# A change to a kernel

A Trainium2 kernel in raw Bass. Each change is traced through the code before it is run; then its result is given, and at the end why.

## The inputs

From the reference program:

~~~python
kernel_name = 'mk_xattn_ffn_d1_seqx_r8_f685d3'
~~~

The reference program's inputs, by name, type and shape:

~~~text
x: float32 [4, 256, 256]
ctx_512: float32 [4, 256, 64]
L0_xattn_Wq: float32 [64, 64]
L0_xattn_Wk: float32 [64, 64]
L0_xattn_gamma_raw: float32 []
L0_ffn_gate_w: float32 [8, 256]
L0_ffn_w1: float32 [8, 128, 256]
L0_ffn_w2: float32 [8, 256, 128]
L0_ffn_w3: float32 [8, 128, 256]
L0_ffn_ws1: float32 [128, 256]
L0_ffn_ws2: float32 [256, 128]
L0_ffn_ws3: float32 [128, 256]
~~~

## The kernel

This version passes the check below. Parts that the changes do not touch are left out, as marked.

~~~python
import concourse.bass as bass
from concourse import mybir
from contextlib import ExitStack
F32 = mybir.dt.float32
F32R = mybir.dt.float32r
ALU = mybir.AluOpType
ACT = mybir.ActivationFunctionType
P = 128
B = 4
N = 256
D = 256
DC = 64
HEADS = 4
T = N // P
KD = D // P
E = 8
INTER = 128
TOPK = int(N * 0.3)
SIM_SCALE = 1.0 / (float(DC // HEADS) ** 0.5 * HEADS)
LOWEST = -3.0e38
ROUNDS = (TOPK + 7) // 8
KTH = (TOPK - 1) % 8
WINDOW = 24
AIM = TOPK - WINDOW // 2 - 1
FIRST_PIVOT = 0.6
DENSITY = 118.0
FILL = 6
SLOTS = 1 + E // 2
def experts_of(slot):
    return [0] if slot == 0 else [2 * slot - 1, 2 * slot]
def attention_ffn(nc, x, ctxT, wqkT, gamma, gateT, w1t, w3t, w2t, ws1t, ws3t, ws2t, out):
    es = ExitStack()
    with es:
        def sb(name, shape, dt=F32):
            return es.enter_context(nc.sbuf_tensor(name, shape, dt))
        def pb(name):
            return es.enter_context(nc.psum_tensor(name, [P, 512], F32))
        def sem(name):
            return es.enter_context(nc.semaphore(name))
# ... lines 40 to 116 left out
        prod = sb("prod", [P, 512])
        gc = [sb(f"gc{i}", [P, 512]) for i in range(2)]
# ... lines 119 to 125 left out
        ps_c = pb("ps_c")
# ... lines 127 to 140 left out
        above_ready = sem("above_ready")
        gamma_tanh = sem("gamma_tanh")
        gamma_ready = sem("gamma_ready")
        gate_hi = sem("gate_hi")
        gate_ready = sem("gate_ready")
        w_hi = sem("w_hi")
        w_lo0 = sem("w_lo0")
        w_lo = sem("w_lo")
        qk_ready = sem("qk_ready")
        qk_copied = sem("qk_copied")
        sim_ready = sem("sim_ready")
        sim_copied = sem("sim_copied")
        tanh_ready = sem("tanh_ready")
        sig_ready = sem("sig_ready")
        stats0_ready = sem("stats0_ready")
# ... lines 156 to 172 left out
        zhi_ready = sem("zhi_ready")
        zlo_ready = sem("zlo_ready")
        logits_ready = sem("logits_ready")
        lgd_ready = sem("lgd_ready")
# ... lines 177 to 179 left out
        combT_copied = sem("combT_copied")
# ... lines 181 to 183 left out
        prod_ready = sem("prod_ready")
        spread_ready = sem("spread_ready")
        gc_ready = sem("gc_ready")
        ghi_ready = sem("ghi_ready")
        glo_ready = sem("glo_ready")
# ... lines 189 to 194 left out
        def _(sp):
            sp.dma_start(wqk_sb[:, :, :], wqkT).then_inc(ctx0_in, 16)
            sp.dma_start(ctx_sb[:, 0:N], ctxT[:, 0:N]).then_inc(ctx0_in, 16)
            sp.dma_start(x_sb[:, 0, :, :], x[0].rearrange("(t p) d -> p t d", p=P)).then_inc(x_in[0], 16)
            sp.dma_start(up_raw[:, 0, 0, :, :], ws1t).then_inc(w_in[0], 16)
            sp.dma_start(up_raw[:, 0, 1, :, :], ws3t).then_inc(w_in[0], 16)
            sp.dma_start(dn_raw[:, 0, :], ws2t).then_inc(w_in[0], 16)
            for s in range(1, SLOTS):
                e = 2 * s - 2
                sp.dma_start(up_raw[:, 1 + e:3 + e, 0, :, :], w1t[:, e:e + 2, :, :]).then_inc(w_in[s], 16)
                sp.dma_start(up_raw[:, 1 + e:3 + e, 1, :, :], w3t[:, e:e + 2, :, :]).then_inc(w_in[s], 16)
                sp.dma_start(dn_raw[:, 1 + e:3 + e, :], w2t[:, e:e + 2, :]).then_inc(w_in[s], 16)
                if s == 1:
                    sp.dma_start(ctx_sb[:, N:], ctxT[:, N:]).then_inc(ctx_in, 16)
            for b in range(1, B):
                sp.dma_start(x_sb[:, b, :, :], x[b].rearrange("(t p) d -> p t d", p=P)).then_inc(x_in[b], 16)
            for b in range(B):
                sp.wait_ge(fin_ready, b + 1)
                sp.dma_start(out[b].rearrange("(t p) d -> p t d", p=P), fin[b][:, :, :]).then_inc(out_done, 16)
            sp.wait_ge(out_done, 16 * B)
        @block.gpsimd
        def _(pool):
            done = [0]
            def link(ins):
                done[0] += 1
                ins.then_inc(pool_self, 1)
                pool.wait_ge(pool_self, done[0])
            def lower_parts(s):
                a, z_ = 2 * s - 1, 2 * s + 1
                pool.wait_ge(w_hi, 2 * s + 1)
                nc.gpsimd.tensor_tensor(up_lo[:, a:z_], up_raw[:, a:z_], up_hi[:, a:z_].bitcast(F32),
                                        ALU.subtract).then_inc(w_lo, 1)
                pool.wait_ge(w_hi, 2 * s + 2)
                nc.gpsimd.tensor_tensor(dn_lo[:, a:z_], dn_raw[:, a:z_], dn_hi[:, a:z_].bitcast(F32),
                                        ALU.subtract).then_inc(w_lo, 1)
            def norm1(b):
                pool.wait_ge(stats1_ready, b + 1)
                link(nc.gpsimd.tensor_scalar(var1[:, :], mv1[:, :, 1], 1e-5, None, ALU.add))
                link(nc.gpsimd.tensor_tensor(rs1[:, :], var1[:, :], minus_half[:, :], ALU.pow))
                if b == 0:
                    pool.wait_ge(gamma_ready, 1)
                link(nc.gpsimd.tensor_scalar(c1[:, :], rs1[:, :], g_rest[:, 0:1], None, ALU.mult))
                nc.gpsimd.tensor_scalar(sc1[:, :], c1[:, :], 1.0, None, ALU.add)
                link(nc.gpsimd.tensor_tensor(mc1[:, :], mv1[:, :, 0], c1[:, :], ALU.mult))
                link(nc.gpsimd.tensor_scalar(bi1[:, :], mc1[:, :], -1.0, None, ALU.mult))
                for t in range(T):
                    last = nc.gpsimd.tensor_scalar(ln1[:, t, :], x_sb[:, b, t, :], sc1[:, t:t + 1],
                                                   bi1[:, t:t + 1], ALU.mult, ALU.add)
                last.then_inc(norm1_done, 1)
            def deviation(b):
                pool.wait_ge(stats0_ready, b + 1)
                link(nc.gpsimd.tensor_tensor(dev[:, :], mv0[:, :, 1], plus_half[:, :], ALU.pow))
                nc.gpsimd.tensor_scalar(step[:, :], dev[:, :], 1.0 / DENSITY, None, ALU.mult).then_inc(step_ready, 1)
            def sigmoid(b):
                pool.wait_ge(tanh_ready, b + 1)
                nc.gpsimd.tensor_scalar(sig[b % 2][:, :, :], sig[b % 2][:, :, :], g_quarter[:, 0:1], g_quarter[:, 0:1],
                                        ALU.mult, ALU.add).then_inc(sig_ready, 1)
            def add_masked(b):
                pool.wait_ge(norm1_done, b + 1)
                pool.wait_ge(masked_ready, T * (b + 1))
                nc.gpsimd.tensor_tensor(base[:, :, :], ln1[:, :, :], masked[:, :, :],
                                        ALU.add).then_inc(base_ready, 1)
            def norm2(b):
                pool.wait_ge(stats2_ready, b + 1)
                link(nc.gpsimd.tensor_scalar(var2[:, :], mv2[:, :, 1], 1e-5, None, ALU.add))
                nc.gpsimd.tensor_tensor(rs2[:, :], var2[:, :], minus_half[:, :], ALU.pow).then_inc(rs2_ready, 1)
            def exps(b):
                pool.wait_ge(lgd_ready, b + 1)
                nc.gpsimd.tensor_tensor(ex[:, :, :], euler[:, :, :], lgd[:, :, :], ALU.pow).then_inc(exp_ready, 1)
            def low_g(b, s):
                i = SLOTS * b + s
                w = N * len(experts_of(s))
                pool.wait_ge(ghi_ready, i + 1)
                nc.gpsimd.tensor_tensor(g_lo[i % 3][:, :w], gc[i % 2][:, :w], g_hi[i % 3][:, :w].bitcast(F32),
                                        ALU.subtract).then_inc(glo_ready, 1)
            nc.gpsimd.memset(plus_half[:, :], 0.5)
            nc.gpsimd.memset(minus_half[:, :], -0.5)
# ... lines 272 to 286 left out
                if half == 0:
                    link(last)
            last.then_inc(pick_ready, 1)
            deviation(0)
            norm1(0)
            sigmoid(0)
            lower_parts(1)
            add_masked(0)
            deviation(1)
            norm2(0)
            sigmoid(1)
            norm1(1)
            exps(0)
            lower_parts(2)
            for b in range(B):
                low_g(b, 0)
                if b == 0:
                    lower_parts(3)
                low_g(b, 1)
                if b + 1 < B:
                    add_masked(b + 1)
                if b == 0:
                    lower_parts(4)
                low_g(b, 2)
                if b + 1 < B:
                    norm2(b + 1)
                if b + 2 < B:
                    deviation(b + 2)
                low_g(b, 3)
                if b + 2 < B:
                    sigmoid(b + 2)
                if b + 1 < B:
                    exps(b + 1)
                    low_g(b, 4)
                if b + 2 < B:
                    norm1(b + 2)
        @block.scalar
        def _(act):
            nc.scalar.preload_act_table(ACT.Silu)
            act.dma_start(gamma_sb[:, :], gamma.partition_broadcast(P)).then_inc(gamma_in, 16)
            act.dma_start(gate_sb[:, :, :], gateT).then_inc(gate_in, 16)
            def upper_parts(s):
                ps = experts_of(s)
                a, z_ = ps[0], ps[-1] + 1
                act.wait_ge(w_in[s], 48)
                nc.scalar.activation(up_hi[:, a:z_], up_raw[:, a:z_], ACT.Copy).then_inc(w_hi, 1)
                nc.scalar.activation(dn_hi[:, a:z_], dn_raw[:, a:z_], ACT.Copy).then_inc(w_hi, 1)
            def copy_qk(b):
                act.wait_ge(qk_ready, b + 1)
                for a in range(2):
                    nc.scalar.activation(qkT[:, a, :], ps_b[a * DC:(a + 1) * DC, 0:N], ACT.Copy)\
                        .then_inc(qk_copied, 1)
            def copy_scores(b):
                v = ps_b[:, :].rearrange("p (t n) -> p t n", t=T)
                if b >= 2:
                    act.wait_ge(masked_ready, T * (b - 1))
                for t in range(T):
                    act.wait_ge(sim_ready, b + 1)
                    nc.scalar.activation(scores[b % 2][:, t, :], v[:, t, :], ACT.Copy).then_inc(sim_copied, 1)
                nc.scalar.activation(sig[b % 2][:, :, :], v, ACT.Tanh, scale=SIM_SCALE / 2).then_inc(tanh_ready, 1)
            def high_z(b):
                act.wait_ge(zT_ready, b + 1)
                if b >= 2:
                    act.wait_ge(u_ready, SLOTS * (b - 1))
                nc.scalar.activation(z_hi[b % 2][:, :, :], ps_b[:, :].rearrange("p (k n) -> p k n", k=KD),
                                     ACT.Copy).then_inc(zhi_ready, 1)
            def copy_logits(b):
                act.wait_ge(lgT_ready, b + 1)
                nc.scalar.activation(lgT[:, :], ps_a[0:2 * E, 0:N], ACT.Copy).then_inc(lgT_copied, 1)
            def copy_combT(b):
                act.wait_ge(combT_ready, b + 1)
                if b >= 1:
                    act.wait_ge(spread_ready, 4 * b)
                nc.scalar.activation(combT[:, :], ps_a[0:2 * E, 0:N], ACT.Copy).then_inc(combT_copied, 1)
            def silu(b, s):
                i = SLOTS * b + s
                w = N * len(experts_of(s))
                act.wait_ge(h_ready, i + 1)
                if i >= 2:
                    act.wait_ge(prod_ready, i - 1)
                nc.scalar.activation(sil[i % 2][:, :w], ps_h[i % 2][:, :w], ACT.Silu).then_inc(silu_ready, 1)
            def high_g(b, s):
                i = SLOTS * b + s
                w = N * len(experts_of(s))
                if s == 0:
                    act.wait_ge(prod_ready, i + 1)
                else:
                    act.wait_ge(gc_ready, 4 * b + s)
                if i >= 3:
                    act.wait_ge(down_done, i - 2)
                nc.scalar.activation(g_hi[i % 3][:, :w], gc[i % 2][:, :w], ACT.Copy).then_inc(ghi_ready, 1)
            copy_qk(0)
            copy_scores(0)
# ... lines 380 to 383 left out
            upper_parts(1)
            copy_scores(1)
            act.wait_ge(gate_in, 16)
            nc.scalar.activation(gate_r[:, :, 0, :], gate_sb[:, :, :], ACT.Copy).then_inc(gate_hi, 1)
            upper_parts(2)
            act.wait_ge(pick_ready, 1)
            nc.scalar.activation(pick_r[:, :, :], pick[:, :, :], ACT.Copy).then_inc(pick_rounded, 1)
            upper_parts(3)
            upper_parts(4)
            high_z(0)
            copy_logits(0)
            for b in range(B):
                silu(b, 0)
                high_g(b, 0)
                if b + 2 < B:
                    copy_qk(b + 2)
                silu(b, 1)
                copy_combT(b)
                high_g(b, 1)
                if b + 2 < B:
                    copy_scores(b + 2)
                silu(b, 2)
                high_g(b, 2)
                silu(b, 3)
                if b + 1 < B:
                    high_z(b + 1)
                high_g(b, 3)
                if b + 1 < B:
                    copy_logits(b + 1)
                silu(b, 4)
                high_g(b, 4)
        @block.vector
        def _(dve):
            done = [0]
            near_mark = [0] * T
            def link(ins):
                done[0] += 1
                ins.then_inc(dve_self, 1)
                dve.wait_ge(dve_self, done[0])
            def stats(src, st, mv, ready):
                for t in range(T):
                    last = nc.vector.bn_stats(st[:, t, :], src[:, t, :])
                link(last)
                for t in range(T):
                    last = nc.vector.bn_aggr(mv[:, t, :], st[:, t, :])
                last.then_inc(ready, 1)
            def norm1(b):
                dve.wait_ge(x_in[b], 16)
                if b >= 1:
                    dve.wait_ge(norm1_done, b)
                stats(x_sb[:, b], st1, mv1, stats1_ready)
            def above_pivot(b, n):
                for t in range(T):
                    last = nc.vector.tensor_scalar(over[:, t, :], scores[b % 2][:, t, :], pivot[n][:, t:t + 1], 0.0,
                                                   ALU.is_gt, ALU.add, accum_out=count[:, t:t + 1])
                return last
            def score_stats(b):
                for t in range(T):
                    dve.wait_ge(sim_copied, T * b + t + 1)
                    last = nc.vector.bn_stats(st0[:, t, :], scores[b % 2][:, t, :])
                link(last)
                for t in range(T):
                    last = nc.vector.bn_aggr(mv0[:, t, :], st0[:, t, :])
                last.then_inc(stats0_ready, 1)
            def find_pivot(b):
                dve.wait_ge(stats0_ready, b + 1)
                dve.wait_ge(step_ready, b + 1)
                link(nc.vector.scalar_tensor_tensor(pivot[0][:, :], dev[:, :], FIRST_PIVOT, mv0[:, :, 0],
                                                    ALU.mult, ALU.add))
                link(above_pivot(b, 0))
                link(nc.vector.scalar_tensor_tensor(delta[:, :], count[:, :], float(AIM), step[:, :],
                                                    ALU.subtract, ALU.mult))
                link(nc.vector.tensor_tensor(pivot[1][:, :], pivot[0][:, :], delta[:, :], ALU.add))
            def drop_above(b):
                link(above_pivot(b, 1))
                link(nc.vector.scalar_tensor_tensor(left[:, :, :], over[:, :, :], LOWEST, scores[b % 2][:, :, :],
                                                    ALU.mult, ALU.add))
            def take_near(b, r):
                for t in range(T):
                    if r > 0:
                        dve.wait_ge(dve_self, near_mark[t])
                        nc.vector.match_replace(out=left[:, t, :], in_to_replace=near[:, t, 8 * r - 8:8 * r],
                                                in_values=left[:, t, :], imm_value=LOWEST).then_inc(dve_self, 1)
                        done[0] += 1
                        near_mark[t] = done[0]
                for t in range(T):
                    if r > 0:
                        dve.wait_ge(dve_self, near_mark[t])
                    nc.vector.max(near[:, t, 8 * r:8 * r + 8], left[:, t, :]).then_inc(dve_self, 1)
                    done[0] += 1
                    near_mark[t] = done[0]
            def pick_kth(b):
                dve.wait_ge(dve_self, near_mark[T - 1])
                dve.wait_ge(above_ready, 1)
                link(nc.vector.tensor_tensor(place[:, :, :], above[:, :, :],
                                             count[:, :].unsqueeze(2).broadcast_to([P, T, WINDOW]), ALU.is_equal))
                if b >= 1:
                    dve.wait_ge(hits_ready, b)
                nc.vector.tensor_reduce(hit[:, :], place[:, :, :], axis=mybir.AxisListType.XY, op=ALU.add)\
                    .then_inc(hit_ready, 1)
                last = nc.vector.tensor_tensor(kth_pick[:, :, :], near[:, :, :], place[:, :, :], ALU.mult)
                link(last)
                link(nc.vector.tensor_reduce(kth[:, :], kth_pick[:, :, :], axis=mybir.AxisListType.X, op=ALU.add))
            def check_hits(b):
                dve.wait_ge(hits_ready, b + 1)
                link(nc.vector.tensor_copy(hits[:, :], ps_a[0:1, 0:1]))
                all_hits = dve.value_load(hits[0:1, 0:1], min_val=0, max_val=N)
                with dve.If(all_hits < N):
                    n = 0
                    for r in range(ROUNDS):
                        src = scores[b % 2] if r == 0 else left
                        for t in range(T):
                            if r > 0:
                                dve.wait_ge(fallback[b], n - 1)
                            nc.vector.max(top8[:, t, :], src[:, t, :]).then_inc(fallback[b], 1)
                            n += 1
                        if r == ROUNDS - 1:
                            break
                        for t in range(T):
                            dve.wait_ge(fallback[b], n - 1)
                            nc.vector.match_replace(out=left[:, t, :], in_to_replace=top8[:, t, :],
                                                    in_values=src[:, t, :], imm_value=LOWEST)\
                                .then_inc(fallback[b], 1)
                            n += 1
                    dve.wait_ge(fallback[b], n)
                    nc.vector.tensor_copy(kth[:, :], top8[:, :, KTH]).then_inc(fallback[b], 1)
                    dve.wait_ge(fallback[b], n + 1)
            def mask(b):
                dve.wait_ge(sig_ready, b + 1)
                for t in range(T):
                    nc.vector.scalar_tensor_tensor(masked[:, t, :], scores[b % 2][:, t, :], kth[:, t:t + 1],
                                                   sig[b % 2][:, t, :], ALU.is_ge, ALU.mult).then_inc(masked_ready, 1)
            def lower_parts0():
                dve.wait_ge(w_hi, 1)
                nc.vector.tensor_tensor(up_lo[:, 0], up_raw[:, 0], up_hi[:, 0].bitcast(F32),
                                        ALU.subtract).then_inc(w_lo0, 1)
                dve.wait_ge(w_hi, 2)
                nc.vector.tensor_tensor(dn_lo[:, 0], dn_raw[:, 0], dn_hi[:, 0].bitcast(F32),
                                        ALU.subtract).then_inc(w_lo0, 1)
            def residual1(b):
                dve.wait_ge(maskT_ready, b + 1)
                dve.wait_ge(base_ready, b + 1)
                if b >= 2:
                    dve.wait_ge(fin_ready, b - 1)
                nc.vector.tensor_tensor(x1[b % 2][:, :, :], base[:, :, :],
                                        ps_a[:, :].rearrange("p (t n) -> p t n", t=T), ALU.add).then_inc(x1_ready, 1)
                dve.wait_ge(x1_ready, b + 1)
                stats(x1[b % 2], st2, mv2, stats2_ready)
            def norm2(b):
                dve.wait_ge(rs2_ready, b + 1)
                dve.wait_ge(stats2_ready, b + 1)
                for t in range(T):
                    nc.vector.tensor_scalar(z[:, t, :], x1[b % 2][:, t, :], mv2[:, t, 0:1], rs2[:, t:t + 1],
                                            ALU.subtract, ALU.mult).then_inc(z_ready, 1)
            def low_z(b):
                dve.wait_ge(zhi_ready, b + 1)
                nc.vector.tensor_tensor(z_lo[b % 2][:, :, :], ps_b[:, :].rearrange("p (k n) -> p k n", k=KD),
                                        z_hi[b % 2][:, :, :].bitcast(F32), ALU.subtract).then_inc(zlo_ready, 1)
            def route_a(b):
                dve.wait_ge(logits_ready, b + 1)
                link(nc.vector.tensor_copy(lgp[:, :, :, :],
                                           ps_a[:, 0:T * 2 * E].rearrange("p (t a e) -> p t a e", t=T, a=2)))
                link(nc.vector.tensor_tensor(lgx[:, :, 0:E], lgp[:, :, 0, :], lgp[:, :, 1, :], ALU.add))
                for t in range(T):
                    last = nc.vector.max(lg8[:, t, :], lgx[:, t, 0:E])
                link(last)
                nc.vector.tensor_copy(take[:, :, 0:2], lg8[:, :, 0:2]).then_inc(dve_self, 1)
                done[0] += 1
                if b >= 1:
                    dve.wait_ge(exp_ready, b)
                nc.vector.tensor_tensor(lgd[:, :, :], lgx[:, :, 0:E], lg8[:, :, 0:1].broadcast_to([P, T, E]),
                                        ALU.subtract).then_inc(lgd_ready, 1)
                dve.wait_ge(dve_self, done[0])
                for t in range(T):
                    last = nc.vector.match_replace(out=rest[:, t, :], in_to_replace=take[:, t, :],
                                                   in_values=lgx[:, t, :], imm_value=LOWEST)
                link(last)
                link(nc.vector.tensor_tensor(chosen[:, :, :], lgx[:, :, 0:E], rest[:, :, 0:E], ALU.not_equal))
            def route_b(b):
                dve.wait_ge(exp_ready, b + 1)
                nc.vector.tensor_reduce(exs[:, :], ex[:, :, :], axis=mybir.AxisListType.X, op=ALU.add)\
                    .then_inc(dve_self, 1)
                done[0] += 1
                nc.vector.tensor_tensor(exc[:, :, :], ex[:, :, :], chosen[:, :, :], ALU.mult)
                dve.wait_ge(dve_self, done[0])
                link(nc.vector.reciprocal(exr[:, :], exs[:, :]))
                link(nc.vector.tensor_tensor(comb[:, :, :], exc[:, :, :],
                                             exr[:, :].unsqueeze(2).broadcast_to([P, T, E]), ALU.mult))
                link(nc.vector.tensor_copy(comb_r[:, :, 0, :], comb[:, :, :]))
                nc.vector.tensor_tensor(comb_r[:, :, 1, :], comb[:, :, :], comb_r[:, :, 0, :].bitcast(F32),
                                        ALU.subtract).then_inc(comb_ready, 1)
            def gate_values(b, s):
                i = SLOTS * b + s
                w = N * len(experts_of(s))
                dve.wait_ge(silu_ready, i + 1)
                dve.wait_ge(u_ready, i + 1)
                if i >= 2:
                    dve.wait_ge(glo_ready, i - 1)
                if s == 0:
                    nc.vector.tensor_tensor(gc[i % 2][:, :w], sil[i % 2][:, :w], ps_u[i % 2][:, :w],
                                            ALU.mult).then_inc(prod_ready, 1)
                else:
                    nc.vector.tensor_tensor(prod[:, :w], sil[i % 2][:, :w], ps_u[i % 2][:, :w],
                                            ALU.mult).then_inc(prod_ready, 1)
                    dve.wait_ge(prod_ready, i + 1)
                    dve.wait_ge(spread_ready, 4 * b + s)
                    nc.vector.tensor_tensor(gc[i % 2][:, :w], prod[:, :w], ps_c[:, :w],
                                            ALU.mult).then_inc(gc_ready, 1)
            def low_g(b, s):
                i = SLOTS * b + s
                dve.wait_ge(gc_ready, 4 * b + s)
                dve.wait_ge(ghi_ready, i + 1)
                nc.vector.tensor_tensor(g_lo[i % 3][:, :], gc[i % 2][:, :], g_hi[i % 3][:, :].bitcast(F32),
                                        ALU.subtract).then_inc(glo_last, 1)
            def residual2(b):
                dve.wait_ge(down_done, SLOTS * (b + 1))
                nc.vector.tensor_tensor(fin[b][:, :, :], x1[b % 2][:, :, :],
                                        ps_y[:, :].rearrange("p (t d) -> p t d", t=T), ALU.add).then_inc(fin_ready, 1)
            norm1(0)
            score_stats(0)
            dve.wait_ge(gamma_tanh, 1)
            nc.vector.tensor_scalar(g_rest[:, :], g_tanh[:, :], -0.5, 0.5, ALU.mult, ALU.add)
            nc.vector.tensor_scalar(g_quarter[:, :], g_tanh[:, :], 0.125, 0.125, ALU.mult, ALU.add)\
                .then_inc(gamma_ready, 1)
            find_pivot(0)
            drop_above(0)
            for r in range(WINDOW // 8):
                take_near(0, r)
            pick_kth(0)
            check_hits(0)
            mask(0)
            score_stats(1)
            dve.wait_ge(gate_hi, 1)
            nc.vector.tensor_tensor(gate_r[:, :, 1, :], gate_sb[:, :, :], gate_r[:, :, 0, :].bitcast(F32),
                                    ALU.subtract).then_inc(gate_ready, 1)
            residual1(0)
            lower_parts0()
            norm2(0)
            norm1(1)
            find_pivot(1)
            low_z(0)
            drop_above(1)
            dve.wait_ge(consts_ready, 1)
            route_a(0)
            take_near(1, 0)
            gate_values(0, 0)
            route_b(0)
            take_near(1, 1)
            take_near(1, 2)
            pick_kth(1)
            for b in range(B):
                if b >= 1:
                    gate_values(b, 0)
                    route_b(b)
                gate_values(b, 1)
                if b >= 1:
                    residual2(b - 1)
                if b + 1 < B:
                    check_hits(b + 1)
                    mask(b + 1)
                gate_values(b, 2)
                if b + 1 < B:
                    residual1(b + 1)
                if b + 2 < B:
                    score_stats(b + 2)
                if b + 1 < B:
                    norm2(b + 1)
                if b + 2 < B:
                    find_pivot(b + 2)
                gate_values(b, 3)
                if b + 2 < B:
                    drop_above(b + 2)
                if b + 1 < B:
                    low_z(b + 1)
                if b + 2 < B:
                    take_near(b + 2, 0)
                if b + 1 < B:
                    route_a(b + 1)
                if b + 2 < B:
                    take_near(b + 2, 1)
                gate_values(b, 4)
                if b + 2 < B:
                    take_near(b + 2, 2)
                    pick_kth(b + 2)
                    norm1(b + 2)
            low_g(B - 1, SLOTS - 1)
            residual2(B - 1)
        @block.tensor
        def _(pe):
            def project(b):
                if b == 0:
                    pe.wait_ge(ctx0_in, 32)
                else:
                    pe.wait_ge(ctx_in, 16)
                    pe.wait_ge(tanh_ready, b)
                    if b >= 2:
                        pe.wait_ge(zlo_ready, b - 1)
                nc.tensor.matmul(ps_b[:, 0:N], wqk_sb[:, :, :].rearrange("p a c -> p (a c)"),
                                 ctx_sb[:, b * N:(b + 1) * N], start=True, stop=True).then_inc(qk_ready, 1)
            def similar(b):
                pe.wait_ge(qk_copied, 2 * b + 2)
                for t in range(T):
                    last = nc.tensor.matmul(ps_b[:, t * N:(t + 1) * N], qkT[:, 0, t * P:(t + 1) * P], qkT[:, 1, :],
                                            start=True, stop=True)
                last.then_inc(sim_ready, 1)
            def sum_hits(b):
                if b >= 1:
                    pe.wait_ge(combT_copied, b)
                pe.wait_ge(ident_ready, 2)
                pe.wait_ge(above_ready, 1)
                pe.wait_ge(hit_ready, b + 1)
                nc.tensor.matmul(ps_a[0:1, 0:1], ones[:, :], hit[:, :], start=True, stop=True).then_inc(hits_ready, 1)
            def transpose_masked(b):
                for t in range(T):
                    pe.wait_ge(masked_ready, T * b + t + 1)
                    for j in range(T):
                        last = nc.tensor.transpose(ps_a[:, j * N + t * P:j * N + (t + 1) * P],
                                                   masked[:, t, j * P:(j + 1) * P], ident[:, :])
                last.then_inc(maskT_ready, 1)
            def transpose_z(b):
                pe.wait_ge(tanh_ready, min(b + 2, B))
                for t in range(T):
                    pe.wait_ge(z_ready, T * b + t + 1)
                    for k in range(KD):
                        last = nc.tensor.transpose(ps_b[:, k * N + t * P:k * N + (t + 1) * P],
                                                   z[:, t, k * P:(k + 1) * P], ident[:, :])
                last.then_inc(zT_ready, 1)
            def logits(b):
                pe.wait_ge(zhi_ready, b + 1)
                if b == 0:
                    pe.wait_ge(gate_ready, 1)
                pe.wait_ge(zlo_ready, b + 1)
                pe.wait_ge(x1_ready, b + 1)
                n = 0
                for zz in (z_hi, z_lo):
                    for k in range(KD):
                        last = nc.tensor.matmul(ps_a[0:2 * E, 0:N], gate_r[:, k, :, :].rearrange("p a e -> p (a e)"),
                                                zz[b % 2][:, k, :], start=(n == 0), stop=(n == 2 * KD - 1))
                        n += 1
                last.then_inc(lgT_ready, 1)
            def transpose_logits(b):
                pe.wait_ge(lgT_copied, b + 1)
                for t in range(T):
                    last = nc.tensor.transpose(ps_a[:, t * 2 * E:(t + 1) * 2 * E], lgT[:, t * P:(t + 1) * P],
                                               ident[0:2 * E, 0:2 * E])
                last.then_inc(logits_ready, 1)
            def transpose_comb(b):
                pe.wait_ge(comb_ready, b + 1)
                for t in range(T):
                    last = nc.tensor.transpose(ps_a[0:2 * E, t * P:(t + 1) * P],
                                               comb_r[:, t, :, :].rearrange("p a e -> p (a e)").bitcast(F32),
                                               ident[:, :])
                last.then_inc(combT_ready, 1)
            def up(b, s):
                i = SLOTS * b + s
                if b == 0:
                    pe.wait_ge(w_hi, 2 * s + 2)
                    if s == 0:
                        pe.wait_ge(w_lo0, 2)
                    else:
                        pe.wait_ge(w_lo, 2 * s)
                if i >= 2:
                    pe.wait_ge(silu_ready, i - 1)
                    pe.wait_ge(prod_ready, i - 1)
                for a, (bank, ready) in enumerate(((ps_h, h_ready), (ps_u, u_ready))):
                    for n, e in enumerate(experts_of(s)):
                        dst = bank[i % 2][:, n * N:(n + 1) * N]
                        m = 0
                        for w, zz in ((up_hi, z_hi), (up_lo, z_hi), (up_hi, z_lo)):
                            if zz is z_lo:
                                pe.wait_ge(zlo_ready, b + 1)
                            for k in range(KD):
                                last = nc.tensor.matmul(dst, w[:, e, a, k, :], zz[b % 2][:, k, :],
                                                        start=(m == 0), stop=(m == 3 * KD - 1))
                                m += 1
                    last.then_inc(ready, 1)
            def spread(b, s):
                if s == 1:
                    pe.wait_ge(combT_copied, b + 1)
                if b == 0 and s == 1:
                    pe.wait_ge(pick_rounded, 1)
                if b > 0 or s > 1:
                    pe.wait_ge(gc_ready, 4 * b + s - 1)
                for n in range(2):
                    last = nc.tensor.matmul(ps_c[:, n * N:(n + 1) * N], pick_r[:, 2 * s - 2 + n, :], combT[:, :],
                                            start=True, stop=True)
                last.then_inc(spread_ready, 1)
            def down(b, s):
                i = SLOTS * b + s
                if s == 0 and b >= 1:
                    pe.wait_ge(fin_ready, b)
                pe.wait_ge(ghi_ready, i + 1)
                if i == SLOTS * B - 1:
                    pe.wait_ge(glo_last, 1)
                else:
                    pe.wait_ge(glo_ready, i + 1)
                for n, e in enumerate(experts_of(s)):
                    for t in range(T):
                        tok = slice(n * N + t * P, n * N + (t + 1) * P)
                        for m, (g, w) in enumerate(((g_hi, dn_hi), (g_hi, dn_lo), (g_lo, dn_hi))):
                            last = nc.tensor.matmul(ps_y[:, t * D:(t + 1) * D], g[i % 3][:, tok], w[:, e, :],
                                                    start=(s == 0 and t == 0 and m == 0),
                                                    stop=(s == SLOTS - 1 and n == 1 and m == 2),
                                                    skip_group_check=True)
                last.then_inc(down_done, 1)
            project(0)
            similar(0)
            project(1)
            similar(1)
            sum_hits(0)
            transpose_masked(0)
            transpose_z(0)
            logits(0)
            transpose_logits(0)
            for b in range(B):
                up(b, 0)
                if b >= 1:
                    down(b - 1, 3)
                if b + 2 < B:
                    project(b + 2)
                up(b, 1)
                transpose_comb(b)
                if b >= 1:
                    down(b - 1, 4)
                if b + 1 < B:
                    sum_hits(b + 1)
                spread(b, 1)
                if b + 2 < B:
                    similar(b + 2)
                up(b, 2)
                if b + 1 < B:
                    transpose_masked(b + 1)
                down(b, 0)
                spread(b, 2)
                up(b, 3)
                if b + 1 < B:
                    transpose_z(b + 1)
                down(b, 1)
                spread(b, 3)
                if b + 1 < B:
                    logits(b + 1)
                down(b, 2)
                if b + 1 < B:
                    transpose_logits(b + 1)
                up(b, 4)
                spread(b, 4)
            down(B - 1, 3)
            down(B - 1, 4)
def kernel(**inputs):
    import numpy as np
    import concourse.bacc as bacc
    from concourse.bass_utils import run_bass_kernel_spmd
    f = {k: np.asarray(v) for k, v in inputs.items()}
    def up_layout(w):
        e = w.shape[0]
        return w.transpose(2, 0, 1).reshape(KD, P, e, INTER).transpose(1, 2, 0, 3)
# ... lines 840 to 854 left out
    args = [nc.dram_tensor(k, v.shape, mybir.dt.from_np(v.dtype), kind="ExternalInput").ap()
            for k, v in arrays.items()]
    args.append(nc.dram_tensor("out_x", (B, N, D), F32, kind="ExternalOutput").ap())
# ... lines 858 to 861 left out
~~~

## The check

Each version is built for the chip and then run in the instruction-level simulator with its race detector on. The run must end, and the outputs must be finite and agree with the reference within bounds. A version can fail by a data race, a semaphore race, a deadlock, NaN or inf, wrong values, a read of memory that it has not written, or a refusal by the build. The simulator fills memory that was never written with NaN and refuses most reads of bytes that still belong to an earlier tile.

## Change 1, to the kernel above

~~~diff
--- before.py
+++ after.py
@@ -144,8 +144,10 @@
         gate_hi = sem("gate_hi")
         gate_ready = sem("gate_ready")
         w_hi = sem("w_hi")
-        w_lo0 = sem("w_lo0")
-        w_lo = sem("w_lo")
+        up_lo0_ready = sem("up_lo0_ready")
+        dn_lo0_ready = sem("dn_lo0_ready")
+        up_lo_ready = sem("up_lo_ready")
+        dn_lo_ready = sem("dn_lo_ready")
         qk_ready = sem("qk_ready")
         qk_copied = sem("qk_copied")
         sim_ready = sem("sim_ready")
@@ -219,14 +221,16 @@
                 done[0] += 1
                 ins.then_inc(pool_self, 1)
                 pool.wait_ge(pool_self, done[0])
-            def lower_parts(s):
+            def lower_up(s):
                 a, z_ = 2 * s - 1, 2 * s + 1
                 pool.wait_ge(w_hi, 2 * s + 1)
                 nc.gpsimd.tensor_tensor(up_lo[:, a:z_], up_raw[:, a:z_], up_hi[:, a:z_].bitcast(F32),
-                                        ALU.subtract).then_inc(w_lo, 1)
+                                        ALU.subtract).then_inc(up_lo_ready, 1)
+            def lower_down(s):
+                a, z_ = 2 * s - 1, 2 * s + 1
                 pool.wait_ge(w_hi, 2 * s + 2)
                 nc.gpsimd.tensor_tensor(dn_lo[:, a:z_], dn_raw[:, a:z_], dn_hi[:, a:z_].bitcast(F32),
-                                        ALU.subtract).then_inc(w_lo, 1)
+                                        ALU.subtract).then_inc(dn_lo_ready, 1)
             def norm1(b):
                 pool.wait_ge(stats1_ready, b + 1)
                 link(nc.gpsimd.tensor_scalar(var1[:, :], mv1[:, :, 1], 1e-5, None, ALU.add))
@@ -290,36 +294,40 @@
             deviation(0)
             norm1(0)
             sigmoid(0)
-            lower_parts(1)
+            lower_up(1)
+            lower_up(2)
             add_masked(0)
             deviation(1)
             norm2(0)
             sigmoid(1)
+            lower_down(1)
+            lower_up(3)
+            lower_up(4)
+            exps(0)
+            low_g(0, 0)
+            lower_down(2)
             norm1(1)
-            exps(0)
-            lower_parts(2)
+            lower_down(3)
+            lower_down(4)
             for b in range(B):
-                low_g(b, 0)
-                if b == 0:
-                    lower_parts(3)
-                low_g(b, 1)
+                if b >= 1:
+                    low_g(b - 1, 4)
+                    low_g(b, 0)
                 if b + 1 < B:
                     add_masked(b + 1)
-                if b == 0:
-                    lower_parts(4)
-                low_g(b, 2)
-                if b + 1 < B:
-                    norm2(b + 1)
                 if b + 2 < B:
                     deviation(b + 2)
+                low_g(b, 1)
+                if b + 2 < B:
+                    sigmoid(b + 2)
+                if b + 1 < B:
+                    norm2(b + 1)
+                low_g(b, 2)
                 low_g(b, 3)
                 if b + 2 < B:
-                    sigmoid(b + 2)
+                    norm1(b + 2)
                 if b + 1 < B:
                     exps(b + 1)
-                    low_g(b, 4)
-                if b + 2 < B:
-                    norm1(b + 2)
         @block.scalar
         def _(act):
             nc.scalar.preload_act_table(ACT.Silu)
@@ -388,20 +396,23 @@
             upper_parts(2)
             act.wait_ge(pick_ready, 1)
             nc.scalar.activation(pick_r[:, :, :], pick[:, :, :], ACT.Copy).then_inc(pick_rounded, 1)
+            copy_qk(2)
             upper_parts(3)
+            copy_scores(2)
             upper_parts(4)
             high_z(0)
+            silu(0, 0)
             copy_logits(0)
+            high_g(0, 0)
+            silu(0, 1)
             for b in range(B):
-                silu(b, 0)
-                high_g(b, 0)
-                if b + 2 < B:
-                    copy_qk(b + 2)
-                silu(b, 1)
+                if b >= 1:
+                    high_g(b - 1, 4)
+                    silu(b, 0)
+                    high_g(b, 0)
+                    silu(b, 1)
                 copy_combT(b)
                 high_g(b, 1)
-                if b + 2 < B:
-                    copy_scores(b + 2)
                 silu(b, 2)
                 high_g(b, 2)
                 silu(b, 3)
@@ -410,8 +421,12 @@
                 high_g(b, 3)
                 if b + 1 < B:
                     copy_logits(b + 1)
+                if b + 3 < B:
+                    copy_qk(b + 3)
                 silu(b, 4)
-                high_g(b, 4)
+                if b + 3 < B:
+                    copy_scores(b + 3)
+            high_g(B - 1, 4)
         @block.vector
         def _(dve):
             done = [0]
@@ -445,17 +460,18 @@
                 for t in range(T):
                     last = nc.vector.bn_aggr(mv0[:, t, :], st0[:, t, :])
                 last.then_inc(stats0_ready, 1)
-            def find_pivot(b):
+            def first_pivot(b):
                 dve.wait_ge(stats0_ready, b + 1)
                 dve.wait_ge(step_ready, b + 1)
                 link(nc.vector.scalar_tensor_tensor(pivot[0][:, :], dev[:, :], FIRST_PIVOT, mv0[:, :, 0],
                                                     ALU.mult, ALU.add))
                 link(above_pivot(b, 0))
+            def second_pivot(b):
                 link(nc.vector.scalar_tensor_tensor(delta[:, :], count[:, :], float(AIM), step[:, :],
                                                     ALU.subtract, ALU.mult))
                 link(nc.vector.tensor_tensor(pivot[1][:, :], pivot[0][:, :], delta[:, :], ALU.add))
+                link(above_pivot(b, 1))
             def drop_above(b):
-                link(above_pivot(b, 1))
                 link(nc.vector.scalar_tensor_tensor(left[:, :, :], over[:, :, :], LOWEST, scores[b % 2][:, :, :],
                                                     ALU.mult, ALU.add))
             def take_near(b, r):
@@ -513,13 +529,14 @@
                 for t in range(T):
                     nc.vector.scalar_tensor_tensor(masked[:, t, :], scores[b % 2][:, t, :], kth[:, t:t + 1],
                                                    sig[b % 2][:, t, :], ALU.is_ge, ALU.mult).then_inc(masked_ready, 1)
-            def lower_parts0():
+            def lower_up0():
                 dve.wait_ge(w_hi, 1)
                 nc.vector.tensor_tensor(up_lo[:, 0], up_raw[:, 0], up_hi[:, 0].bitcast(F32),
-                                        ALU.subtract).then_inc(w_lo0, 1)
+                                        ALU.subtract).then_inc(up_lo0_ready, 1)
+            def lower_down0():
                 dve.wait_ge(w_hi, 2)
                 nc.vector.tensor_tensor(dn_lo[:, 0], dn_raw[:, 0], dn_hi[:, 0].bitcast(F32),
-                                        ALU.subtract).then_inc(w_lo0, 1)
+                                        ALU.subtract).then_inc(dn_lo0_ready, 1)
             def residual1(b):
                 dve.wait_ge(maskT_ready, b + 1)
                 dve.wait_ge(base_ready, b + 1)
@@ -577,18 +594,21 @@
                 w = N * len(experts_of(s))
                 dve.wait_ge(silu_ready, i + 1)
                 dve.wait_ge(u_ready, i + 1)
-                if i >= 2:
-                    dve.wait_ge(glo_ready, i - 1)
                 if s == 0:
+                    if i >= 2:
+                        dve.wait_ge(glo_ready, i - 1)
                     nc.vector.tensor_tensor(gc[i % 2][:, :w], sil[i % 2][:, :w], ps_u[i % 2][:, :w],
                                             ALU.mult).then_inc(prod_ready, 1)
                 else:
                     nc.vector.tensor_tensor(prod[:, :w], sil[i % 2][:, :w], ps_u[i % 2][:, :w],
                                             ALU.mult).then_inc(prod_ready, 1)
-                    dve.wait_ge(prod_ready, i + 1)
-                    dve.wait_ge(spread_ready, 4 * b + s)
-                    nc.vector.tensor_tensor(gc[i % 2][:, :w], prod[:, :w], ps_c[:, :w],
-                                            ALU.mult).then_inc(gc_ready, 1)
+            def weigh_values(b, s):
+                i = SLOTS * b + s
+                if i >= 2:
+                    dve.wait_ge(glo_ready, i - 1)
+                dve.wait_ge(prod_ready, i + 1)
+                dve.wait_ge(spread_ready, 4 * b + s)
+                nc.vector.tensor_tensor(gc[i % 2][:, :], prod[:, :], ps_c[:, :], ALU.mult).then_inc(gc_ready, 1)
             def low_g(b, s):
                 i = SLOTS * b + s
                 dve.wait_ge(gc_ready, 4 * b + s)
@@ -605,7 +625,9 @@
             nc.vector.tensor_scalar(g_rest[:, :], g_tanh[:, :], -0.5, 0.5, ALU.mult, ALU.add)
             nc.vector.tensor_scalar(g_quarter[:, :], g_tanh[:, :], 0.125, 0.125, ALU.mult, ALU.add)\
                 .then_inc(gamma_ready, 1)
-            find_pivot(0)
+            lower_up0()
+            first_pivot(0)
+            second_pivot(0)
             drop_above(0)
             for r in range(WINDOW // 8):
                 take_near(0, r)
@@ -617,55 +639,59 @@
             nc.vector.tensor_tensor(gate_r[:, :, 1, :], gate_sb[:, :, :], gate_r[:, :, 0, :].bitcast(F32),
                                     ALU.subtract).then_inc(gate_ready, 1)
             residual1(0)
-            lower_parts0()
+            first_pivot(1)
             norm2(0)
-            norm1(1)
-            find_pivot(1)
+            second_pivot(1)
             low_z(0)
             drop_above(1)
+            take_near(1, 0)
+            gate_values(0, 0)
             dve.wait_ge(consts_ready, 1)
             route_a(0)
-            take_near(1, 0)
-            gate_values(0, 0)
+            gate_values(0, 1)
+            take_near(1, 1)
+            lower_down0()
             route_b(0)
-            take_near(1, 1)
             take_near(1, 2)
+            weigh_values(0, 1)
             pick_kth(1)
+            norm1(1)
             for b in range(B):
+                if b + 1 < B:
+                    check_hits(b + 1)
+                    mask(b + 1)
                 if b >= 1:
                     gate_values(b, 0)
                     route_b(b)
-                gate_values(b, 1)
-                if b >= 1:
+                    gate_values(b, 1)
                     residual2(b - 1)
-                if b + 1 < B:
-                    check_hits(b + 1)
-                    mask(b + 1)
+                    weigh_values(b, 1)
+                if b + 2 < B:
+                    score_stats(b + 2)
+                    norm1(b + 2)
+                    first_pivot(b + 2)
                 gate_values(b, 2)
+                weigh_values(b, 2)
                 if b + 1 < B:
                     residual1(b + 1)
                 if b + 2 < B:
-                    score_stats(b + 2)
+                    second_pivot(b + 2)
                 if b + 1 < B:
                     norm2(b + 1)
-                if b + 2 < B:
-                    find_pivot(b + 2)
                 gate_values(b, 3)
+                weigh_values(b, 3)
+                if b + 1 < B:
+                    low_z(b + 1)
                 if b + 2 < B:
                     drop_above(b + 2)
-                if b + 1 < B:
-                    low_z(b + 1)
-                if b + 2 < B:
                     take_near(b + 2, 0)
-                if b + 1 < B:
-                    route_a(b + 1)
-                if b + 2 < B:
                     take_near(b + 2, 1)
-                gate_values(b, 4)
-                if b + 2 < B:
                     take_near(b + 2, 2)
                     pick_kth(b + 2)
-                    norm1(b + 2)
+                if b + 1 < B:
+                    route_a(b + 1)
+                gate_values(b, 4)
+                weigh_values(b, 4)
             low_g(B - 1, SLOTS - 1)
             residual2(B - 1)
         @block.tensor
@@ -676,7 +702,7 @@
                 else:
                     pe.wait_ge(ctx_in, 16)
                     pe.wait_ge(tanh_ready, b)
-                    if b >= 2:
+                    if b >= 3:
                         pe.wait_ge(zlo_ready, b - 1)
                 nc.tensor.matmul(ps_b[:, 0:N], wqk_sb[:, :, :].rearrange("p a c -> p (a c)"),
                                  ctx_sb[:, b * N:(b + 1) * N], start=True, stop=True).then_inc(qk_ready, 1)
@@ -687,8 +713,10 @@
                                             start=True, stop=True)
                 last.then_inc(sim_ready, 1)
             def sum_hits(b):
-                if b >= 1:
-                    pe.wait_ge(combT_copied, b)
+                if b == 1:
+                    pe.wait_ge(combT_copied, 1)
+                elif b >= 2:
+                    pe.wait_ge(lgd_ready, b)
                 pe.wait_ge(ident_ready, 2)
                 pe.wait_ge(above_ready, 1)
                 pe.wait_ge(hit_ready, b + 1)
@@ -701,7 +729,7 @@
                                                    masked[:, t, j * P:(j + 1) * P], ident[:, :])
                 last.then_inc(maskT_ready, 1)
             def transpose_z(b):
-                pe.wait_ge(tanh_ready, min(b + 2, B))
+                pe.wait_ge(tanh_ready, max(3, min(b + 2, B)))
                 for t in range(T):
                     pe.wait_ge(z_ready, T * b + t + 1)
                     for k in range(KD):
@@ -739,9 +767,9 @@
                 if b == 0:
                     pe.wait_ge(w_hi, 2 * s + 2)
                     if s == 0:
-                        pe.wait_ge(w_lo0, 2)
+                        pe.wait_ge(up_lo0_ready, 1)
                     else:
-                        pe.wait_ge(w_lo, 2 * s)
+                        pe.wait_ge(up_lo_ready, s)
                 if i >= 2:
                     pe.wait_ge(silu_ready, i - 1)
                     pe.wait_ge(prod_ready, i - 1)
@@ -772,6 +800,10 @@
                 i = SLOTS * b + s
                 if s == 0 and b >= 1:
                     pe.wait_ge(fin_ready, b)
+                if b == 0 and s == 0:
+                    pe.wait_ge(dn_lo0_ready, 1)
+                elif b == 0:
+                    pe.wait_ge(dn_lo_ready, s)
                 pe.wait_ge(ghi_ready, i + 1)
                 if i == SLOTS * B - 1:
                     pe.wait_ge(glo_last, 1)
@@ -786,48 +818,53 @@
                                                     stop=(s == SLOTS - 1 and n == 1 and m == 2),
                                                     skip_group_check=True)
                 last.then_inc(down_done, 1)
-            project(0)
-            similar(0)
-            project(1)
-            similar(1)
+            for b in range(3):
+                project(b)
+                similar(b)
             sum_hits(0)
             transpose_masked(0)
             transpose_z(0)
+            up(0, 0)
             logits(0)
+            up(0, 1)
             transpose_logits(0)
+            up(0, 2)
+            down(0, 0)
+            transpose_comb(0)
+            spread(0, 1)
+            sum_hits(1)
             for b in range(B):
-                up(b, 0)
                 if b >= 1:
-                    down(b - 1, 3)
-                if b + 2 < B:
-                    project(b + 2)
-                up(b, 1)
-                transpose_comb(b)
+                    up(b, 0)
+                    up(b, 1)
+                    down(b - 1, 4)
+                    transpose_comb(b)
+                    spread(b, 1)
+                    up(b, 2)
+                if b + 1 < B:
+                    transpose_masked(b + 1)
                 if b >= 1:
-                    down(b - 1, 4)
-                if b + 1 < B:
-                    sum_hits(b + 1)
-                spread(b, 1)
-                if b + 2 < B:
-                    similar(b + 2)
-                up(b, 2)
-                if b + 1 < B:
-                    transpose_masked(b + 1)
-                down(b, 0)
+                    down(b, 0)
                 spread(b, 2)
                 up(b, 3)
                 if b + 1 < B:
                     transpose_z(b + 1)
                 down(b, 1)
                 spread(b, 3)
+                down(b, 2)
                 if b + 1 < B:
                     logits(b + 1)
-                down(b, 2)
+                if b + 3 < B:
+                    project(b + 3)
+                up(b, 4)
                 if b + 1 < B:
                     transpose_logits(b + 1)
-                up(b, 4)
                 spread(b, 4)
-            down(B - 1, 3)
+                if b + 3 < B:
+                    similar(b + 3)
+                down(b, 3)
+                if b + 2 < B:
+                    sum_hits(b + 2)
             down(B - 1, 4)
 def kernel(**inputs):
     import numpy as np
~~~

### Trace

1. Hunks in the diff's order.
   - Semaphores: `w_lo0` and `w_lo` become `up_lo0_ready`, `dn_lo0_ready`, `up_lo_ready`, `dn_lo_ready`.
   - Pool: `lower_parts` splits into `lower_up` and `lower_down`. The queue is reordered, and `low_g(b,4)` moves to the start of the next trip.
   - ACT: `copy_qk(2)`, `copy_scores(2)`, `silu(0,0)` and `silu(0,1)` move before the loop, batch 3 moves to the end of trip 0, and `high_g(b,4)` slips one trip.
   - DVE: `find_pivot` splits, with `above_pivot(b,1)` moved into `second_pivot`. `lower_parts0` splits. `gate_values` loses its `gc` half to `weigh_values`. The queue is reordered.
   - PE: the `project` guard becomes `b >= 3`, `sum_hits` waits on `lgd_ready` for b>=2, and `transpose_z` waits on `max(3, ...)`. `up` and `down` take the split weight waits, and the queue is reordered.

2. Weight parts. `up(0,s)` waits `w_hi >= 2s+2`, so `up_hi` and `dn_hi` of slot s are in place, and `up_lo_ready >= s`. Pool runs `lower_up` 1,2,3,4 in that order, so count s means slot s. `lower_down` also runs 1..4, and `down(0,s)` waits `dn_lo_ready >= s`. Slot 0 uses two DVE semaphores with one increment each. Later batches follow on PE's queue. Each new semaphore has one producing engine, so no mixed count exists.

3. Is `ps_b` (one bank) free at each write? `project(1)` and `project(2)` wait tanh_ready 1 and 2, after ACT's reads of the earlier scores. `similar(2)` waits qk_copied 6. `transpose_z(0)` waits tanh_ready 3, so batch 2's scores are out. `transpose_z(1)` follows `up(0,0)`, which waited zlo_ready 1, so DVE's read of z(0) is over. `project(3)` waits zlo_ready 2. The dropped guard at b=2 covered a z(0) read that now comes later, behind tanh 3. `transpose_z(2)` waits tanh 4. Closed for every batch.

4. `ps_a`. After `sum_hits(0)`, `transpose_masked(0)` waits masked_ready 1, which DVE raises after its linked copy of the hit count. `logits(0)` waits x1_ready 1, `transpose_logits(0)` waits lgT_copied 1, `transpose_comb(0)` waits comb_ready 1, and `sum_hits(1)` waits combT_copied 1.
   Trip 0 ends with `sum_hits(2)` on lgd_ready 2. `route_a(1)` raises that after `link(...tensor_copy(lgp...))`, the only DVE read of the bank there.
   Could `transpose_comb(1)` then overwrite the hit count unread? It waits comb_ready 2. DVE issues `check_hits(2)`, whose PSUM copy is linked, before `route_b(1)`, so no. `transpose_masked(2)` follows `spread(1,1)`, which waits combT_copied 2. `sum_hits(3)` takes lgd_ready 3 likewise.

5. Scores and sig. `copy_scores(2)` writes `scores[0]` and `sig[0]` after masked_ready 2, i.e. both tiles of `mask(0)`. `copy_scores(3)` waits 4, which is `mask(1)`, with `check_hits(1)` ahead of it on DVE. Pool's `sigmoid(2)` and `sigmoid(3)` wait tanh 3 and 4. `qkT` is rewritten only after qk_ready 3 and 4, behind the earlier `similar` on PE; the Trainium skill's TensorE page states that matmuls complete in program order.

6. Pivot data. `first_pivot(1)` and `second_pivot(1)` are separated by `norm2(0)`, which touches neither `count` nor `step`. Each same-engine read-after-write is linked, including `above_pivot(b,1)` before `drop_above`. Can Pool's `deviation(2)` overwrite `step` early? It waits stats0_ready 3, raised after `second_pivot(1)`. `first_pivot(2)` overwrites `count` after `pick_kth(1)`, whose read is linked. `kth` is rewritten by `pick_kth(2)` after `mask(1)`, and `pick_kth(3)` comes after `mask(2)`. `hit` is guarded by hits_ready.

7. `prod` is one buffer now held longer: `gate_values(0,1)` writes it, then `route_b(0)` runs, then `weigh_values(0,1)` reads it after prod_ready 2. `gate_values(0,2)` comes only after that. In trip 1 only `residual2(0)` stands between. No second gate precedes its weigh. The full-width slice is 512, which equals w for s>=1, so no unwritten column is read. `gc[i % 2]` waits glo_ready i-1 in both writers, and each Pool `low_g` had itself waited for `high_g`, so both readers of i-2 are done.
   `g_hi[i % 3]` waits down_done i-2, and `g_lo` follows `ghi_ready`.

8. Other reuse. `z_hi[0]` for batch 2 waits u_ready 5, and `logits(0)` stands earlier on PE; `z_lo[0]` follows zhi_ready. `masked` is rewritten by `mask(1)` after `residual1(0)`, which waited maskT_ready and base_ready. `base` and `ln1`: `add_masked(1)` waits masked_ready 4 and norm1_done 2, and precedes Pool's `norm1(2)`. `mv1` waits norm1_done. `combT` waits spread_ready 4b. `ps_c` waits the previous gc_ready. `x1[0]` waits fin_ready 1, and `ps_y` waits the same.

9. Deadlock, startup. ACT's `copy_scores(2)` needs `mask(0)`, which needs `sum_hits(0)`, after `similar(2)` on PE. That needs `copy_qk(2)`, already earlier on ACT, and `pick_ready`, Pool's first work. No cycle. DVE's `lower_up0` needs w_hi 1; `upper_parts(0)` and `copy_qk(1)` are not printed (lines 380 to 383 left out), so their place is not judged.
   Then `low_z(0)` → `up(0,0)` → `silu(0,0)` → `gate_values(0,0)`. `copy_logits(0)` follows that silu, and `transpose_logits(0)` follows `up(0,1)`, which needs w_hi 4 and up_lo 1. `route_a(0)` → Pool `exps(0)`, behind `lower_up(4)` on w_hi 9, available after `mask(0)`. `low_g(0,0)` and `lower_down0`, issued before `route_b(0)`, let `down(0,0)` go; then `transpose_comb(0)`, `spread(0,1)`, `sum_hits(1)`. `gate_values(0,1)` needs silu 2, free of combT.

10. Deadlock, trip 0. DVE `norm1(2)` needs Pool `norm1(1)`, before Pool's loop. `first_pivot(2)` needs `deviation(2)`, behind `add_masked(1)`, which needs only `mask(1)`. `norm2(1)` needs Pool's `low_g(0,1)`, `sigmoid(2)` and then `norm2(1)`; all inputs exist. `up(0,4)` waits silu 3 and prod 3; `route_a(1)` needs `transpose_logits(1)` behind it, with `copy_logits(1)` needing gc_ready 3, issued earlier. `copy_scores(3)` waits `similar(3)`, behind `spread(0,4)` on gc_ready 3. Satisfied.

11. Trip 1. ACT `high_g(0,4)` needs gc_ready 4. `up(1,0)` needs silu 4 and prod 4, `up(1,1)` needs 5 and 5. `down(0,4)` needs glo_ready 5, first on Pool in that trip. `residual2(0)` needs down_done 5, and PE issues `down(0,4)` before `transpose_comb(1)`, so DVE's later `weigh_values(1,1)` is reachable. Pool's `deviation(3)` needs `score_stats(3)`, behind that weigh, whose glo_ready 5 is already issued. No cycle.
    Last trip: Pool does i=15..18, DVE waits glo_ready 18 for i=19, does `low_g(3,4)` itself, and PE takes `glo_last`. `down(3,3)` sits in the loop and `down(3,4)` after it: 20 increments, matching `residual2(3)`.

12. Weighing. No buffer or count stayed open, and arithmetic per batch is unchanged. The riskiest new access is the early `sum_hits(2)` into `ps_a`, closed by `pe.wait_ge(lgd_ready, b)` before it and DVE's `check_hits` before `route_b` after it. A clean run is expected, the remaining doubt being the unprinted ACT lines and the density of the schedule.

Verdict before the run: it passes the check (chance of passing: 89 in 100).

### Result

The version read memory that it had not written, or went out of bounds.

~~~text
RuntimeError: Attempt to read data for sbuf tensor z_hi0 (id: 69) accessed memory that's uninitialized
~~~

## Trying a fix

The message says that a read of the SBUF tensor `z_hi0` found bytes never written; its id, 69, only identifies the tensor. The sole writer for batch 0 is ACT's `high_z(0)`, which raises `zhi_ready` to 1. Before the change PE issued `logits(0)` ahead of `up(0, 0)`, and its `pe.wait_ge(zhi_ready, b + 1)` covered both. The change puts `up(0, 0)` first. Inside `up`, the first four matmuls of an expert and half read `z_hi`; `pe.wait_ge(zlo_ready, b + 1)` comes only before the `z_lo` pair. Weight waits say nothing of z. The repair must order PE's first `z_hi` read after `high_z(b)`. A wait at the head of `up` for slot 0 does so and keeps the new order. Later slots follow on PE's queue, and later batches still pass `logits(b)` first.

~~~diff
--- before.py
+++ after.py
@@ -765,4 +765,6 @@
             def up(b, s):
                 i = SLOTS * b + s
+                if s == 0:
+                    pe.wait_ge(zhi_ready, b + 1)
                 if b == 0:
                     pe.wait_ge(w_hi, 2 * s + 2)
~~~

`up(0, 0)` now starts only after ACT has written `z_hi[0]`. No cycle arises: `high_z(0)` needs `transpose_z(0)`, already ahead on PE, and the ACT work before it needs nothing from `up`. The count is b + 1, one increment per batch, and for b >= 1 `logits(b)` has already waited for it. The remaining doubt is a race or deadlock elsewhere in the reordered queues, which the early stop could have hidden; a recount found none. Chance of passing: 89 in 100.

The patched version passed the check.

The run bears out the cause and the patch cures the fault; it was not run on a chip. For b >= 1 the added wait is already met, since `logits(b)` comes first on the queue. It gives up no sound overlap, because even the first matmul of `up(0, 0)` needs `z_hi[0]`. No other printed place needs mending. That the ACT work ahead of `high_z(0)` needs nothing from `up` partly rests on left-out lines 380 to 383.

## Why change 1 failed

The Trainium skill's architecture page gives the rule: engines run in parallel and synchronize only through semaphores. `logits(0)` had lent its wait to every `up(0, s)` issued after it on the same queue. `up(0, 0)`, issued before it, gets no order from that wait.

A chip would be exposed too: the matmuls could use old SBUF contents and give wrong sums (not run).

The trace in hindsight. Step 9 went wrong. It wrote the chain "`low_z(0)` → `up(0,0)`" and treated that arrow as an order for all of `up`, while testing it only for deadlock. The arrow holds only from the fifth matmul on, because the `zlo_ready` wait stands inside the loop under `if zz is z_lo`.

No step asked who writes `z_hi[0]` before the first read at the new place of `up(0, 0)`. Step 2 traced the weight operands of `up` and left out the moving operand. Step 8 checked `z_hi[0]` only for its rewrite in batch 2, which does hold. Step 12's statement that no buffer stayed open is therefore false.

Reading `up` from its top would have shown it: the waits there name `w_hi` and `up_lo0_ready`, and the `i >= 2` waits are skipped at i = 0. In the failing version the tensor queue waits for `zhi_ready` only in `logits`, now issued later. Step 10 was also loose in one place: `add_masked(1)` needs `norm1_done` 2 as well as `mask(1)`.

To carry over. When a change moves a block ahead of another on the same queue, list the waits that the overtaken block supplied and check each operand of the moved block from its first read, since a wait inside its loop protects only the instructions after it.
